# A change to a kernel

A Trainium2 kernel in raw Bass. Each change is traced through the code before it is run; then its result is given, and at the end why.

## The inputs

From the reference program:

~~~python
kernel_name = 'mk_prb_d1_jaxref_r8_6c5516'
~~~

The reference program's inputs, by name, type and shape:

~~~text
L0_attn_hidden_states: float32 [4, 1024, 128]
L0_attn_Wq: float32 [128, 128]
L0_attn_bq: float32 [128]
L0_attn_Wk: float32 [32, 128]
L0_attn_bk: float32 [32]
L0_attn_Wv: float32 [32, 128]
L0_attn_bv: float32 [32]
L0_attn_Wo: float32 [128, 128]
L0_attn_bo: float32 [128]
L0_ffn_w_gate: int32 [384, 128]
L0_ffn_w_up: int32 [384, 128]
L0_ffn_w_down: int32 [128, 384]
~~~

## The kernel

This version passes the check below. Parts that the changes do not touch are left out, as marked.

~~~python
import itertools
from contextlib import ExitStack
import concourse.bass as bass
from concourse import mybir
F32 = mybir.dt.float32
BF16 = mybir.dt.bfloat16
I32 = mybir.dt.int32
ALU = mybir.AluOpType
ACT = mybir.ActivationFunctionType
AX = mybir.AxisListType
B, T, D = 4, 1024, 128
H, G = 16, 4
HD = D // H
KV = H // G
HID = 384
P = 128
W = 512
NT = T // P
NTT = B * NT
NG = B * KV
PARTS = 3
# ... lines 22 to 25 left out
PAIRS = G // 2
NH = T // W
HT = NT // NH
STEPS = NH * NT
HW = W // 2
SLOTS = 2
HU = G * HT * 2
AU = NH * HU
PER = AU // STEPS
LEAD = 48
# ... lines 36 to 38 left out
SG = G * STEPS
CH = T * B // NG
CT = CH // P
FC = HID // P
VC = 32
SCALE = HD ** -0.5
DEQUANT = 1.0 / 127.0
EPS = 1e-5
C_S0, C_Q, C_S1 = 0, 2 * D, 3 * D
C_V = C_S1 + 2 * 64
C_O = C_V + 32
C_ALL = C_O + D
B_S0, B_S1, B_Q, B_V = 0, 2, 4, 5
ORDER = (0, 1, 3, 7, 6, 4, 2, 5)
ROTATED = (1, 3, 5, 7, 0, 2, 4, 6)
# ... lines 54 to 67 stand in the diff
          10: (GATE, 2), 11: (UP, 2), 13: (NEG_T, 0), 16: (CTX, 1)}
FOR_NEXT = ((GATE, 0), (UP, 0), (GATE, 1), (UP, 1), (GATE, 2), (UP, 2), (NEG_T, 0))
MIDDLE = (GATE, UP, DOWN, PROJ)
OUTS = 2 * B
def output_steps(u):
    return {9: (STAGE, u), 12: (PROJ, 2 * u), 14: (PROJ, 2 * u + 1)}
OUT_AT = {KV * (b + 1) + 1 + h: output_steps(2 * b + h) for b in range(B - 1) for h in range(2)}
# ... lines 75 to 77 left out
def step_order(g, s):
    units = [(MAX, n) for n in range(PER * s + LEAD, PER * (s + 1) + LEAD) if g < NG - 1 or n < AU]
# ... lines 80 to 83 left out
def group_order(g):
    if g < 0:
        return [(MAX, AU + LEAD + i) for i in range(PER)]
# ... lines 87 to 92 left out
def unit(a):
    h, r = divmod(a, AU // NH)
# ... lines 95 to 112 left out
def attention_swiglu(nc, x, wf, wi, biases, bo, tables, tables_last, identity, select, out):
# ... lines 114 to 117 left out
    with ExitStack() as ctx:
        def sb(name, shape, dt=F32):
            return ctx.enter_context(nc.sbuf_tensor(name, shape, dt))
        def sem(name):
            return ctx.enter_context(nc.semaphore(name))
        def sems(name, n=2):
            return [sem(f"{name}{i}") for i in range(n)]
# ... lines 125 to 127 left out
        wf_sb = sb("wf_sb", [P, C_ALL])
        wi_sb = sb("wi_sb", [P, 3 * HID], I32)
        w_ffn = sb("w_ffn", [P, 3 * HID])
# ... lines 131 to 135 left out
        xn_T = sb("xn_T", [P, B * T])
        ctx_all = sb("ctx_all", [P, NT, NG, G * HD])
        v_all = sb("v_all", [P, NT, NG, HD])
# ... lines 139 to 149 left out
        neg_max = sb("neg_max", [P, 2 * 2, PARTS, PAIRS * HT], BF16)
        neg_max_T = sb("neg_max_T", [PARTS * G * HT, P], BF16)
        th = sb("th", [P, FC, CH])
        gu = sb("gu", [P, FC, 2 * CH])
        gated = sb("gated", [P, FC, CH])
        hid = sb("hid", [P, FC, CH])
        rec = sb("rec", [P, NH, HT, G])
        stats = sb("stats", [P, NTT, 6])
        mv = sb("mv", [P, NTT, 2])
        sums = sb("sums", [P, 2, NT])
        centre = sb("centre", [P, NT])
        ve = sb("ve", [P, NTT])
        sd = sb("sd", [P, NTT])
        rc = sb("rc", [P, NTT])
        nw = sb("nw", [P, NTT])
        rstd = sb("rstd", [P, NTT])
        shift = sb("shift", [P, NTT])
        xn = sb("xn", [P, B, NT, D])
        t1, t2 = (probs[:, 0, 2 * i:2 * i + 2, :].rearrange("p a c -> p (a c)") for i in range(2))
        rot, res = (ctx_all[:, i * NT // 2:(i + 1) * NT // 2, :, :].rearrange("p t g c -> p (t g c)")[:, 0:T]
                    for i in range(2))
        part = sb("part", [P, 2, PARTS, T], BF16)
        v_T = sb("v_T", [P, T])
        raw = [sb("raw0", [P, 2, T])[:, :, :],
               xn[:, 0:2, :, :].rearrange("p n t d -> p n (t d)"),
               xn[:, 2:4, :, :].rearrange("p n t d -> p n (t d)"), sb("raw", [P, 2, T])[:, :, :]]
        ctx_T = v_T
# ... lines 177 to 183 stand in the diff
            return banks[:, 4 + (slot - LEAD - 1) % FIRST_RING, :]
        def first_slot(a):
            return a + (a > NEG_BEHIND)
# ... lines 187 to 193 stand in the diff
        w_later_in = sem("w_later_in")
        const_in = sem("const_in")
        ffn_in = sem("ffn_in")
        ones_set = sem("ones_set")
        ones_done = sem("ones_done")
        stat = sem("stat")
        sum_done = sem("sum_done")
        eps_done = sem("eps_done")
        rope_last_in = sem("rope_last_in")
        sd_done = sem("sd_done")
# ... lines 204 to 208 left out
        xnt_done = sem("xnt_done")
        proj_ps = sem("proj_ps")
        rope_mul = sem("rope_mul")
        rope_sum = sem("rope_sum")
# ... lines 213 to 219 stand in the diff
        q_dma = sems("q_dma", B)
        k_stored = sems("k_stored")
        q_stored_too = sems("q_stored_too")
        vt_ps = sem("vt_ps")
        vt_done = sem("vt_done")
        v_ps = sem("v_ps")
        v_done = sem("v_done")
        w_done = sem("w_done")
# ... lines 228 to 230 left out
        select_done = sem("select_done")
        twin_in = sems("twin_in", B)
        bo_added = sem("bo_added")
        qa_loaded = sems("qa_loaded")
        qc_loaded = sems("qc_loaded")
# ... lines 236 to 247 left out
        ffn_up = sem("ffn_up")
        gu_done = sem("gu_done")
# ... lines 250 to 266 left out
        end_T_done = sem("end_T_done")
        NEG = 4
        NEG_ROWS = PARTS * PAIRS * HT
        Q_STEPS = 7
# ... lines 271 to 277 stand in the diff
        def normalise(eng, ops, b, done, halves=1):
            for t in range(NT):
                n = b * NT + t
                last = ops.tensor_scalar(xn[:, b, t, :], y_all[:, n, :], rstd[:, n:n + 1], shift[:, n:n + 1],
                                         ALU.mult, ALU.add)
                if (t + 1) % (NT // halves) == 0:
                    last.then_inc(done, 1)
        HALF = [slice(h * W, (h + 1) * W) for h in range(2)]
        END = [slice(i * HW, (i + 1) * HW) for i in range(2)]
        END_T = HT // 2
        @block.sync
        def _(sp):
            def load_x(b, tiles):
                sp.dma_start(y_all[:, b * NT + tiles.start:b * NT + tiles.stop, :],
                             x[b].rearrange("(t p) d -> p t d", p=P)[:, tiles, :]).then_inc(x_in[b], 16)
            load_x(0, slice(0, NT))
            load_x(1, slice(0, HT))
            for b in range(2, B):
                load_x(b, slice(0, NT))
            sp.dma_start(wf_sb[:, C_Q:C_ALL], wf[:, C_Q:C_ALL]).then_inc(w_later_in, 16)
            sp.dma_start(rope_last[:, :, :], tables_last).then_inc(rope_last_in, 16)
            def load_k(g, k_buf, loaded):
                for e in range(2):
# ... lines 301 to 304 left out
                    sp.dma_start(k_buf[e * E_ROWS:e * E_ROWS + MAX_ROW, :], rows).then_inc(loaded, 16)
            def load_q(g, q_buf, loaded):
                for e in range(2):
# ... lines 308 to 312 left out
                    rows = slice(e * E_ROWS, e * E_ROWS + MAX_ROW)
                    if q_buf in qa:
                        sp.dma_start(q_buf[rows, :, :], heads).then_inc(loaded, 16)
                    else:
                        for h in range(NH):
                            sp.dma_start(q_buf[rows, h, :, :], heads[:, :, h * W:(h + 1) * W]).then_inc(loaded, 16)
# ... lines 319 to 321 left out
            def load_neg(g, h, par):
                sp.wait_ge(neg_T_done, NH * g + h + 1)
                for e in range(2):
                    rows = qc[par][e * E_ROWS + MAX_ROW:e * E_ROWS + SCORE_ROW, h, :, :]
                    sp.dma_start(rows.rearrange("n a c -> n (a c)"),
                                 neg_max_T[e * NEG_ROWS:(e + 1) * NEG_ROWS, :]).then_inc(neg_loaded, 16)
            def store_first(n):
                for i, (in_k, in_q) in enumerate(BLOCKS):
                    if in_k == n:
                        sp.dma_start(k_rows[i, :, :], part[:, 0, n, :]).then_inc(k_stored[0], 16)
                    if in_q == n:
                        sp.dma_start(q_rows[0, i, :, :], part[:, 0, n, :]).then_inc(q_stored_too[0], 16)
            def store_last(n):
                for i, (in_k, in_q) in enumerate(BLOCKS):
                    if in_k == n:
                        sp.dma_start(k_later[:, i, :, :],
                                     part[G * HD:P, 1, n, :]).then_inc(k_stored[1], 16)
                    if in_q == n:
# ... lines 340 to 346 stand in the diff
            sp.wait_ge(select_done, 2 * (1 + PAIRS))
            for e in range(2):
                rows = slice(e * E_ROWS, e * E_ROWS + MAX_ROW)
                sp.dma_start(kc[0][rows, :], ka[0][rows, :]).then_inc(qc_loaded[0], 16)
                for h in range(NH):
# ... lines 352 to 359 stand in the diff
            sp.wait_ge(q_stored_too[0], BLOCK_DMAS)
            load_parts(1, qa[1], ka[1], qa_loaded[1])
            load_neg(0, 0, 0)
            for b in range(1, B):
                load_twins(b)
            def group(g, par, left):
                if left > 1:
                    sp.wait_ge(pv_done, STEPS * g + SLOTS)
                    load_parts(g + 1, qc[1 - par], kc[1 - par], qc_loaded[1 - par])
                load_neg(g, 1, par)
                if g == 0:
                    sp.wait_ge(q_step, Q_STEPS)
                    for n in range(PARTS):
                        store_last(n)
                if g == 1:
                    sp.wait_ge(k_stored[1], BLOCK_DMAS)
                    sp.wait_ge(q_stored_too[1], BLOCK_DMAS)
                if left > 2:
                    sp.wait_ge(a_ready, AU * (g + 1))
                    if (g + 2) % KV == 0:
                        sp.wait_ge(q_dma[(g + 2) // KV], BLOCK_DMAS)
# ... lines 381 to 385 left out
            for u in range(2 * OUTS):
                sp.wait_ge(o_done, u + 1)
                sp.dma_start(out[u // 4, (u % 4) * HW:(u % 4 + 1) * HW, :].rearrange("(t p) d -> p t d", p=P),
                             y_all[:, u * HT // 2:(u + 1) * HT // 2, :]).then_inc(out_stored, 16)
            sp.wait_ge(out_stored, 16 * 2 * OUTS)
        @block.gpsimd
        def _(pool):
            for i in range(2):
                for e in range(2):
                    nc.gpsimd.memset(kc[i][e * E_ROWS + 32:(e + 1) * E_ROWS, :], 1.0).then_inc(ones_set, 1)
            pool.wait_ge(ones_set, 4)
            pool.sem_inc(hid_done, FC)
# ... lines 398 to 407 stand in the diff
            for b in range(2, B):
                normalise(pool, nc.gpsimd, b, xn_done_pool)
# ... lines 410 to 416 stand in the diff
                    pool.wait_ge(twin_in[i], TWIN_DMAS)
                table = rope if i else rope_last
                nc.gpsimd.tensor_tensor(rows, rows, table[:, 0, :], ALU.mult).then_inc(q_step, 1)
                nc.gpsimd.tensor_tensor(twin, twin, table[:, 1, :], ALU.mult).then_inc(q_step, 1)
                pool.wait_ge(q_step, n + 2)
            def high_later(i):
                slot, n = (i + 1) % 2, Q_STEPS * i
                rows, twin = (raw[i][:, k, :] for k in range(2))
                nc.gpsimd.tensor_tensor(rows, rows, twin, ALU.add).then_inc(q_step, 1)
                if i in (1, 2):
                    pool.wait_ge(k_stored[i - 1], BLOCK_DMAS)
                    pool.wait_ge(q_stored_too[i - 1], BLOCK_DMAS)
                    pool.wait_ge(select_ps, 2 * (1 + PAIRS))
# ... lines 430 to 432 left out
                nc.gpsimd.tensor_copy(part[:, slot, 0, :], rows).then_inc(q_step, 1)
                pool.wait_ge(q_step, n + 4)
            def low_later(i):
                slot, n = (i + 1) % 2, Q_STEPS * i
                rows, twin = (raw[i][:, k, :] for k in range(2))
                nc.gpsimd.tensor_tensor(twin, rows, part[:, slot, 0, :], ALU.subtract).then_inc(q_step, 1)
                pool.wait_ge(q_step, n + 5)
                nc.gpsimd.tensor_copy(part[:, slot, 1, :], twin).then_inc(q_step, 1)
                pool.wait_ge(q_step, n + 6)
                nc.gpsimd.tensor_tensor(part[:, slot, 2, :], twin, part[:, slot, 1, :],
                                        ALU.subtract).then_inc(q_step, 1)
# ... lines 444 to 496 left out
            def store_later(b):
                for i, (_, n) in enumerate(BLOCKS):
                    pool.dma_start(q_rows[b, i, :, :], part[:, (b + 1) % 2, n, :]).then_inc(q_dma[b], 16)
# ... lines 500 to 524 left out
        def _(act):
            act.dma_start(ident[:, :], identity).then_inc(ident_in, 16)
            act.dma_start(wf_sb[:, 0:C_Q], wf[:, 0:C_Q]).then_inc(w_in, 16)
            act.dma_start(y_all[:, NT + HT:2 * NT, :],
                          x[1].rearrange("(t p) d -> p t d", p=P)[:, HT:NT, :]).then_inc(x_in[1], 16)
            act.dma_start(bias_sb[:, :], biases).then_inc(const_in, 16)
            act.dma_start(rope[:, :, :], tables).then_inc(const_in, 16)
            act.dma_start(select_sb[:, :], select.bitcast(BF16)).then_inc(select_in, 16)
            act.dma_start(wi_sb[:, :], wi).then_inc(ffn_in, 16)
            act.dma_start(bo_sb[:, :], bo.partition_broadcast(P)).then_inc(bo_in, 16)
            act.sem_inc(exp_done, G)
            def root(tiles, n):
                act.wait_ge(stat, n)
                nc.scalar.activation(sd[:, tiles], ve[:, tiles], ACT.Sqrt).then_inc(sd_done, 1)
# ... lines 539 to 545 stand in the diff
                nc.scalar.activation(part[:, 0, 0, HALF[h]], rot[:, HALF[h]], ACT.Copy).then_inc(part_hi, 1)
            def split_mid(h):
                act.wait_ge(part_res, h + 1)
                nc.scalar.activation(part[:, 0, 1, HALF[h]], res[:, HALF[h]], ACT.Copy).then_inc(part_mid, 1)
# ... lines 550 to 557 stand in the diff
                nc.scalar.activation(rows, select_bank(i), ACT.Copy).then_inc(select_done, 1)
            def copy_neg(g, h, ps):
                act.wait_ge(neg_T_ps, NH * g + h + 1)
                nc.scalar.activation(neg_max_T[:, :], ps.bitcast(BF16)[0:PARTS * G * HT, 0:P],
                                     ACT.Copy, scale=-1.0).then_inc(neg_T_done, 1)
            def copy_ctx_T(u, ps):
# ... lines 564 to 566 left out
                nc.scalar.activation(ctx_T[:, (u % 2) * W:(u % 2 + 1) * W], ps, ACT.Copy).then_inc(ctx_T_done, 1)
            def exps(g, s, heads):
                for j in heads:
                    if j == 0:
                        act.wait_ge(pv_done, STEPS * g + s + 1)
# ... lines 572 to 629 stand in the diff
            def group(g, left):
                slot = ring_slots(g)
                for s in range(1, STEPS + (left > 1)):
                    after = (g + (s + 1) // STEPS, (s + 1) % STEPS)
# ... lines 634 to 638 left out
                    for kind, n in todo:
                        if kind == GATE:
                            act.wait_ge(hid_done, FC * (g + 1) + n + 1)
                            act.wait_ge(ffn_up, 2 * (FC * (g + 1) + n) + 1)
                            nc.scalar.activation(th[:, n, :], bank(slot)[:, 0:CH], ACT.Tanh,
                                                 scale=0.5).then_inc(gu_done, 1)
                            nc.scalar.activation(gu[:, n, 0:CH], bank(slot)[:, 0:CH], ACT.Copy).then_inc(gu_done, 1)
                        if kind == UP:
                            act.wait_ge(ffn_up, 2 * (FC * (g + 1) + n) + 2)
                            nc.scalar.activation(gu[:, n, CH:2 * CH], bank(slot)[:, 0:CH],
                                                 ACT.Copy).then_inc(gu_done, 1)
# ... lines 650 to 654 left out
                    if more:
                        exps(*after, range(n_ahead, G))
                    if s % NT == NT - 1:
                        act.wait_ge(pv_done, STEPS * g + s + 1 + SLOTS)
                        if more:
                            nc.scalar.activation(acc_sb[:, s // NT, :], acc_ps[:, :], ACT.Copy).then_inc(acc_copied, 1)
                        else:
                            for i in range(2):
                                nc.scalar.activation(acc_sb[:, s // NT, END[i]], acc_ps[:, END[i]],
                                                     ACT.Copy).then_inc(end_copied, 1)
                if left == 1:
                    act.wait_ge(o_ps, 2 * (OUTS - 2))
                    for i in range(2):
                        act.wait_ge(end_T_ps, i + 1)
                        nc.scalar.activation(ctx_T[:, W + i * HW:W + (i + 1) * HW], bank(slot + 2 + i)[:, 0:HW],
                                             ACT.Copy).then_inc(end_T_done, 1)
            exps(0, 1, range(G))
# ... lines 672 to 674 left out
        def _(dve):
            dve.sem_inc(normed, 1)
            dve.sem_inc(acc_copied, 1)
            for i in range(2):
                nc.vector.memset(v_grp[i][:, :, :], 0.0)
            nc.vector.memset(neg_max[:, :, :, :], 0.0)
            nc.vector.memset(nought[:, :], 0.0)
# ... lines 682 to 698 stand in the diff
                nc.vector.reciprocal(rc[:, tiles], sd[:, tiles]).then_inc(newton, 1)
                dve.wait_ge(newton, n + 1)
                nc.vector.tensor_tensor(nw[:, tiles], ve[:, tiles], rc[:, tiles], ALU.mult).then_inc(newton, 1)
                dve.wait_ge(newton, n + 2)
                nc.vector.tensor_tensor(nw[:, tiles], nw[:, tiles], rc[:, tiles], ALU.mult).then_inc(newton, 1)
                dve.wait_ge(newton, n + 3)
                nc.vector.tensor_scalar(nw[:, tiles], nw[:, tiles], -0.5, 1.5, ALU.mult, ALU.add).then_inc(newton, 1)
                dve.wait_ge(newton, n + 4)
                nc.vector.tensor_tensor(rstd[:, tiles], nw[:, tiles], rc[:, tiles], ALU.mult).then_inc(newton, 1)
                dve.wait_ge(newton, n + 5)
                nc.vector.scalar_tensor_tensor(shift[:, tiles], mv[:, tiles, 0], -1.0, rstd[:, tiles], ALU.mult,
                                               ALU.mult).then_inc(rstd_done, 1)
            def rotate(h, n):
                dve.wait_ge(proj_ps, 2 * h + n + 1)
# ... lines 713 to 726 stand in the diff
                nc.vector.tensor_tensor(rot[:, HALF[h]], t1[:, HALF[h]], t2[:, HALF[h]], ALU.add)\
                    .then_inc(rope_sum, 1)
            def rest_of_high(h):
                dve.wait_ge(rope_sum, h + 1)
# ... lines 731 to 755 stand in the diff
                col = (j % 2 * PAIRS + j // 2) * HT + t
                nc.vector.tensor_reduce(out=mx[:, h, col, k:k + 1], in_=ps, op=ALU.max,
                                        axis=AX.X).then_inc(max_done, 1)
            def max_rows(g, h):
                dve.wait_ge(max_done, HU * (NH * g + h + 1))
                nc.vector.tensor_tensor(row_max[:, h, :], mx[:, h, :, 0], mx[:, h, :, 1],
                                        ALU.max).then_inc(row_done, 1)
            def maximum(g, a, ps):
                reduce_max(g, a, ps)
                if (a + 1) % HU == 0:
                    half = (a + 1) // HU - 1
                    dve.wait_ge(neg_step, NEG * (NH * g + half - 1))
                    max_rows(g + half // NH, half % NH)
            for a in range(LEAD):
                if a == 1:
                    root(slice(2 * NT, NTT), 2)
                reduce_max(0, a, first_bank(first_slot(a)))
                if a == HU - 1:
                    max_rows(0, 0)
            def add_ffn(g, t, ps):
                dve.wait_ge(bo_added, g // KV + 1)
                dve.wait_ge(ffn_down, CT * (g + 1) + t + 1)
                chunk = y_all[:, CT * g + t, :]
                nc.vector.tensor_tensor(chunk, chunk, ps[:, 0:D], ALU.add).then_inc(y_done, 1)
            def normalise_context(g, h, ps):
                ps = ps.rearrange("p (t j c) -> p t j c", t=HT, j=G)
# ... lines 782 to 784 left out
                nc.vector.tensor_tensor(context_half(g, h), ps[:, :, :, 0:HD],
                                        rec[:, h, :, :].unsqueeze(3).to_broadcast([P, HT, G, HD]),
                                        ALU.mult).then_inc(normed, 1)
            def normalise_end(i, ps):
                ps = ps[:, 0:HW].rearrange("p (t j c) -> p t j c", t=END_T, j=G)
                tiles = slice(i * END_T, (i + 1) * END_T)
                dve.wait_ge(end_ps, i + 1)
                nc.vector.reciprocal(rec[:, NH - 1, tiles, :], ps[:, :, :, HD]).then_inc(end_rec, 1)
# ... lines 793 to 796 left out
            def add_attention(u, ps):
                dve.wait_ge(o_ps, u + 1)
                piece = y_all[:, u * HT // 2:(u + 1) * HT // 2, :]
                nc.vector.tensor_tensor(piece, piece, ps[:, 0:HW].rearrange("p (t d) -> p t d", d=D),
                                        ALU.add).then_inc(o_done, 1)
# ... lines 802 to 817 left out
            for i in range(PER):
                maximum(0, LEAD + i, bank(i - PER))
# ... lines 820 to 822 left out
        def _(pe):
            pe.sem_inc(pv_done, SLOTS)
            pe.sem_inc(ffn_down, CT)
            def keep_busy(n):
                for _ in range(n):
                    nc.tensor.matmul(acc_ps[:, 0:P], ident[:, :], ident[:, :], start=True, stop=True)
            pe.wait_ge(ident_in, 16)
            keep_busy(IDLE_X)
            pe.wait_ge(w_in, 16)
            def transpose_xn(b, h):
                if b == 0:
                    pe.wait_ge(xn_done, h + 1)
                else:
# ... lines 836 to 849 stand in the diff
                    last = nc.tensor.matmul(s_ps[32 * b:32 * b + 32, n, h, :], wf_sb[:, c:c + 32],
                                            xn_T[:, b * T + h * W:b * T + (h + 1) * W], start=True, stop=True)
                return last
            for h in range(2):
                transpose_xn(0, h)
            for h in range(2):
                pe.wait_ge(xnt_done, h + 1)
                for n in range(2):
                    project(C_S0, 0, n, h).then_inc(proj_ps, 1)
            def replicate(h, n):
                if n == 0:
                    pe.wait_ge(part_hi, h + 1)
# ... lines 862 to 882 stand in the diff
                rows = slice(j % 2 * E_ROWS, j % 2 * E_ROWS + MAX_ROW)
                nc.tensor.matmul(ps, qa[par][rows, j // 2, t * P:(t + 1) * P],
                                 ka[par][rows, k * W:(k + 1) * W], start=True, stop=True).then_inc(a_ready, 1)
# ... lines 886 to 890 left out
            def scores(g, par, s, j):
                kt, h = s % NT, s // NT
                u = G * s + j
                if kt == 0 and j == 0:
                    pe.wait_ge(neg_loaded, (NH * g + h + 1) * 2 * 16)
                if score_before(g, u) is None:
                    pe.wait_ge(max_done, AU * g + AU - 1 + u - TAIL_U - 1)
                else:
                    pe.wait_ge(exp_done, SG * g + score_before(g, u) + 1 + G)
# ... lines 900 to 908 stand in the diff
                if a == HU:
                    pe.wait_ge(select_done, 2 * (1 + PAIRS))
                if a >= FIRST_RING:
                    pe.wait_ge(max_done, a + 1 - FIRST_RING + (NEG_BEHIND < a <= NEG_BEHIND + FIRST_RING))
                if a == NEG_BEHIND + FIRST_RING:
                    pe.wait_ge(neg_T_done, 1)
# ... lines 915 to 973 stand in the diff
                    pe.wait_ge(v_grp_done, g + 1)
                if kt == 0:
                    pe.wait_ge(acc_copied, NH * g + h + 1)
                pe.wait_ge(exp_done, SG * g + G * (s + 1) + G)
                for j in range(G):
                    last = nc.tensor.matmul(acc_ps[VC * j:VC * (j + 1), :], v_grp[par][:, kt, :],
                                            probs[:, s % SLOTS, j, :], start=(kt == 0), stop=(kt == NT - 1))
                last.then_inc(pv_done, 1)
            def ffn_down_proj(g, t, ps):
                pe.wait_ge(hid_done, FC * (g + 2))
                for c in range(FC):
                    last = nc.tensor.matmul(ps[:, 0:D], hid[:, c, t * P:(t + 1) * P],
                                            w_ffn[:, 2 * HID + c * D:2 * HID + (c + 1) * D],
                                            start=(c == 0), stop=(c == FC - 1))
                last.then_inc(ffn_down, 1)
            def transpose_context(g, h, ps):
                pe.wait_ge(acc_copied, NH * g + h + 2)
                for t in range(HT):
                    last = nc.tensor.transpose(ps[:, t * P:(t + 1) * P], acc_sb[:, h, t * P:(t + 1) * P],
                                               ident[:, :])
                last.then_inc(ctx_ps, 1)
            def transpose_stage(u, ps):
                b, h = u // 2, u % 2
                pe.wait_ge(normed, NH * (KV * b + KV - 1) + h + 2)
                for t in range(HT):
                    last = nc.tensor.transpose(ps[:, t * P:(t + 1) * P],
                                               ctx_all[:, h * HT + t, b * KV:(b + 1) * KV, :]
                                               .rearrange("p g c -> p (g c)"), ident[:, :])
                last.then_inc(ctx_T_ps, 1)
            def transpose_end(i, ps):
                pe.wait_ge(end_copied, i + 1)
                for t in range(END_T):
                    c = i * HW + t * P
                    last = nc.tensor.transpose(ps[:, t * P:(t + 1) * P], acc_sb[:, NH - 1, c:c + P], ident[:, :])
                last.then_inc(end_ps, 1)
            def stage_end(i, ps):
                pe.wait_ge(end_normed, i + 1)
                for t in range(END_T):
                    last = nc.tensor.transpose(ps[:, t * P:(t + 1) * P],
# ... lines 1013 to 1015 left out
            def project_out(u, ps):
# ... lines 1017 to 1020 left out
                for t in range(HT // 2):
                    c = u % 4 * HW + t * P
                    last = nc.tensor.matmul(ps[:, t * D:(t + 1) * D], ctx_T[:, c:c + P], wf_sb[:, C_O:C_O + D],
# ... lines 1024 to 1046 left out
            def take(g, par, slot, order, before):
                last = slot_before(g, slot)
# ... lines 1049 to 1082 left out
            def group(g, pair, par, left):
                order, before = group_order(g), group_order(g - 1)
# ... lines 1085 to 1118 left out
def kernel(**inputs):
# ... lines 1120 to 1131 left out
    def sets(q, k):
        first, last = np.concatenate([q[:FIRST_Q * HD], k]), q[FIRST_Q * HD:]
# ... lines 1134 to 1139 left out
    tiles = [np.concatenate([q] + [k] * (B - 1)) for q, k in (last[0:2], last[2:4])]
# ... lines 1141 to 1170 left out
~~~

## The check

Each version is built for the chip and then run in the instruction-level simulator with its race detector on. The run must end, and the outputs must be finite and agree with the reference within bounds. A version can fail by a data race, a semaphore race, a deadlock, NaN or inf, wrong values, a read of memory that it has not written, or a refusal by the build. The simulator fills memory that was never written with NaN and refuses most reads of bytes that still belong to an earlier tile. The race detector takes semaphore waits and drains, with what follows from them, as order. Queue order serves between TensorE's matmuls and transposes, except in the row-tile case below; on another engine it does not order a compute instruction's write after an earlier compute instruction's read, whatever the distance. It also counts as data races, when nothing orders them, two engines on one PSUM bank and 32-partition quadrant, reads included; two matmuls from different row tiles of one tiling mode into one bank and quadrant; and two Pool instructions in which different Q7 cores both read or both write the same 16 partitions, the cores being counted from each operand's start partition. A wait on an engine's compute instruction covers its earlier compute instructions. Most reads of SBUF or PSUM bytes last written under another tensor's name are refused, padding included.

## Change 1, to the kernel above

~~~diff
--- before.py
+++ after.py
@@ -54,14 +54,12 @@
 TWINS = (((0, 5), (1, 6)), ((5, 6), (0, 1)), ((6, 7), (7, 8)), ((7, 8), (6, 7)))
 assert all(ORDER[r] == ROTATED[ORDER[w]] for ws, rs in TWINS for w, r in zip(range(*ws), range(*rs)))
 FIRST_Q = H - G
-PROJECTED = (0, 1, 2, 3)
 LATER_IN = {0: 1, 2: 2, 4: 3}
 BIAS_IN = {1: 2, 3: 3}
-assert len(PROJECTED) == B
-PE_XN, PE_FFN, PE_S1, PE_V = (2, 4, 10, 12, 14, 16), (5, 7, 9), (18, 20, 22, 24), (26, 28)
-PE_VT, PE_Q = (33, 35), (30, 32, 37, 39, 41, 43)
-IDLE_X, IDLE_PARTS = 20, (3, 3, 0, 4, 2, 4)
-NEG_BEHIND = HU + 4
+PE_XN, PE_FFN, PE_Q1, PE_V = (2, 4, 12, 14, 16, 18), 6, (8, 10), (20, 22)
+PE_S1, PE_VT, PE_Q = (24, 26, 28, 30), (32, 34), (36, 38, 40, 42)
+IDLE_X, IDLE_PARTS = 20, (3, 3, 0)
+NEG_BEHIND = HU + 5
 MAX, GATE, UP, DOWN, NEG_T, CTX, STAGE, PROJ = "max", "gate", "up", "down", "neg_T", "ctx", "stage", "proj"
 CTX_END, STAGE_END = "ctx_end", "stage_end"
 JOB_AT = {1: (DOWN, 0), 2: (DOWN, 1), 3: (GATE, 0), 4: (UP, 0), 5: (NEG_T, 1), 6: (GATE, 1), 7: (UP, 1), 8: (CTX, 0),
@@ -177,7 +175,8 @@
         acc_ps = ctx.enter_context(nc.psum_tensor("acc_ps", [P, W], F32))
         banks = ctx.enter_context(nc.psum_tensor("banks", [P, S_BANKS + RING, W], F32))
         s_ps = banks[:, 0:4, :].rearrange("p (n h) w -> p n h w", n=2)
-        xnt_banks = (banks[:, 0, :], acc_ps[:, :])
+        def xnt_bank(b, h):
+            return banks[:, 2 + h, :] if b == 1 else (banks[:, 0, :], acc_ps[:, :])[h]
         def bank(slot):
             return banks[:, ring_bank(slot), :]
         def first_bank(slot):
@@ -187,7 +186,7 @@
         def select_bank(i):
             return banks[:, (6, 4, 5, 1, 2, 3)[i], :]
         def first_ffn_bank(c):
-            return banks[:, (2, 3, 1)[c], :]
+            return (banks[:, 0, :], acc_ps[:, :], banks[:, 1, :])[c]
         x_in = sems("x_in", B)
         ident_in = sem("ident_in")
         w_in = sem("w_in")
@@ -213,7 +212,7 @@
         part_hi = sem("part_hi")
         part_res = sem("part_res")
         part_mid = sem("part_mid")
-        part_lo = sems("part_lo")
+        part_lo = sem("part_lo")
         q_ps = sem("q_ps")
         raw_done = sem("raw_done")
         q_step = sem("q_step")
@@ -271,7 +270,10 @@
         DMAS = 16 * 2 * 2
         DMAS_C = 16 * 2 * (NH + 1)
         BLOCK_DMAS = 16 * len(BLOCKS)
+        X_DMAS = (16, 32, 16, 16)
+        SUMS = 2 * HT + 2
         TWIN_DMAS = 16 * len(TWINS)
+        RAW_Q, RAW_LAST = {1: 1, 2: 4, 3: 5}, (2, 3)
         block = ctx.enter_context(nc.Block())
         def context_half(g, h):
             return ctx_all[:, h * HT:(h + 1) * HT, g, :].rearrange("p t (j d) -> p t j d", j=G)
@@ -340,7 +342,7 @@
                         sp.dma_start(q_last[:, i, :, :],
                                      part[0:G * HD, 1, n, :]).then_inc(q_stored_too[1], 16)
             def load_twins(b):
-                sp.wait_ge(raw_done, 2 + b)
+                sp.wait_ge(raw_done, RAW_Q[b])
                 for (w0, w1), (r0, r1) in TWINS:
                     sp.dma_start(raw[b][w0 * H:w1 * H, 1, :], raw[b][r0 * H:r1 * H, 0, :]).then_inc(twin_in[b], 16)
             sp.wait_ge(ones_set, 4)
@@ -352,8 +354,7 @@
                     sp.dma_start(qc[0][rows, h, :, :], qa[0][rows, :, h * W:(h + 1) * W]).then_inc(qc_loaded[0], 16)
             sp.wait_ge(part_hi, 2)
             sp.wait_ge(part_mid, 2)
-            for h in range(2):
-                sp.wait_ge(part_lo[h], 1)
+            sp.wait_ge(part_lo, 2)
             for n in range(PARTS):
                 store_first(n)
             sp.wait_ge(k_stored[0], BLOCK_DMAS)
@@ -398,10 +399,6 @@
             pool.wait_ge(ffn_in, 16)
             for n, scale in ((slice(0, 2 * HID), DEQUANT), (slice(2 * HID, 3 * HID), 0.5 * DEQUANT)):
                 nc.gpsimd.tensor_scalar(w_ffn[:, n], wi_sb[:, n], scale, None, ALU.mult).then_inc(w_done, 1)
-            pool.wait_ge(part_res, 1)
-            pool.wait_ge(part_mid, 1)
-            nc.gpsimd.tensor_tensor(part[:, 0, 2, HALF[0]], res[:, HALF[0]], part[:, 0, 1, HALF[0]],
-                                    ALU.subtract).then_inc(part_lo[0], 1)
             pool.wait_ge(rstd_done, 2)
             normalise(pool, nc.gpsimd, 1, xn_done_pool)
             pool.wait_ge(rstd_done, 3)
@@ -410,7 +407,7 @@
             def rotate_later(i):
                 n = Q_STEPS * i
                 rows, twin = (raw[i][:, k, :] for k in range(2))
-                pool.wait_ge(raw_done, 2 + i)
+                pool.wait_ge(raw_done, RAW_Q[i] if i else RAW_LAST[1])
                 if i == 0:
                     pool.wait_ge(rope_last_in, 16)
                 else:
@@ -539,7 +536,7 @@
             def copy_xn_T(b):
                 for h in range(2):
                     act.wait_ge(xnt_ps, 2 * b + h + 1)
-                    nc.scalar.activation(xn_T[:, b * T + h * W:b * T + (h + 1) * W], xnt_banks[h],
+                    nc.scalar.activation(xn_T[:, b * T + h * W:b * T + (h + 1) * W], xnt_bank(b, h),
                                          ACT.Copy).then_inc(xnt_done, 1)
             def split_high(h):
                 act.wait_ge(rope_sum, h + 1)
@@ -550,8 +547,9 @@
             def copy_later(i, n):
                 k = 0 if i else n
                 col = B_Q if i else B_S1 + n
-                act.wait_ge(q_ps, 2 + i if i else n + 1)
-                nc.scalar.activation(raw[i][:, k, :], s_ps[:, n, :, :].rearrange("p a c -> p (a c)"), ACT.Identity,
+                made = RAW_Q[i] if i else RAW_LAST[n]
+                act.wait_ge(q_ps, made)
+                nc.scalar.activation(raw[i][:, k, :], s_ps[:, i % 2 if i else 1 - n, :, :].rearrange("p a c -> p (a c)"), ACT.Identity,
                                      bias=bias_sb[:, col:col + 1]).then_inc(raw_done, 1)
             def copy_rows(i, rows):
                 act.wait_ge(select_ps, i + 1)
@@ -572,58 +570,65 @@
                     act.wait_ge(scores_ready, SG * g + G * s + j + 1)
                     nc.scalar.activation(probs[:, s % SLOTS, j, :], banks[:, score_bank(g, G * s + j), :], ACT.Exp,
                                          scale=SCALE).then_inc(exp_done, 1)
-            def root_later(tiles, made, n):
-                act.wait_ge(made, n)
-                nc.scalar.activation(sd[:, tiles], ve[:, tiles], ACT.Sqrt).then_inc(sd_done, 1)
+            def root_later(tiles, n, i):
+                act.wait_ge(eps_done, i)
+                root(tiles, n)
             def sum_tiles(b):
-                act.wait_ge(x_in[b], 32)
-                for t in range(NT):
+                k, n = (b - 1) * HT, (b - 1) * SUMS
+                act.wait_ge(x_in[b], X_DMAS[b])
+                for t in range(HT):
                     nc.scalar.activation(xn[:, b, t, :], y_all[:, b * NT + t, :], ACT.Identity,
-                                         accum_out=sums[:, 0, t:t + 1]).then_inc(sum_done, 1)
-                act.wait_ge(sum_done, NT)
-                nc.scalar.activation(centre[:, :], sums[:, 0, :], ACT.Copy, scale=-1.0 / D).then_inc(sum_done, 1)
-                nc.scalar.activation(mv[:, b * NT:(b + 1) * NT, 0], sums[:, 0, :], ACT.Copy,
+                                         accum_out=sums[:, 0, k + t:k + t + 1]).then_inc(sum_done, 1)
+                act.wait_ge(sum_done, n + HT)
+                nc.scalar.activation(centre[:, k:k + HT], sums[:, 0, k:k + HT], ACT.Copy,
+                                     scale=-1.0 / D).then_inc(sum_done, 1)
+                nc.scalar.activation(mv[:, b * NT:b * NT + HT, 0], sums[:, 0, k:k + HT], ACT.Copy,
                                      scale=1.0 / D).then_inc(sum_done, 1)
-            def sum_squares(b):
-                act.wait_ge(sum_done, NT + 2)
-                for t in range(NT):
+            def sum_squares(b, tiles):
+                k = (b - 1) * HT
+                act.wait_ge(sum_done, (b - 1) * SUMS + HT + 2)
+                for t in tiles:
                     nc.scalar.activation(xn[:, b, t, :], y_all[:, b * NT + t, :], ACT.Square,
-                                         bias=centre[:, t:t + 1], accum_out=sums[:, 1, t:t + 1]).then_inc(sum_done, 1)
+                                         bias=centre[:, k + t:k + t + 1],
+                                         accum_out=sums[:, 1, k + t:k + t + 1]).then_inc(sum_done, 1)
             root(slice(0, NT), 2 * NT + 1)
             sum_tiles(1)
+            sum_squares(1, range(HT))
             copy_xn_T(0)
-            sum_squares(1)
+            root_later(slice(NT, 2 * NT), 3 * NT + 2, 1)
+            sum_tiles(2)
             split_high(0)
+            sum_squares(2, range(HT // 2))
             split_mid(0)
-            root_later(slice(NT, 2 * NT), eps_done, 1)
+            sum_squares(2, range(HT // 2, HT))
+            split_high(1)
             copy_rows(0, ka[0][:, HALF[0]])
-            split_high(1)
             copy_rows(1, qa[0][:, 0, HALF[0]])
             split_mid(1)
             copy_rows(2, qa[0][:, 1, HALF[0]])
             copy_rows(3, ka[0][:, HALF[1]])
             for i in range(PAIRS):
                 copy_rows(4 + i, qa[0][:, i, HALF[1]])
-            root(slice(2 * NT, NTT), 6 * NT + 2)
+            root_later(slice(2 * NT, NTT), 6 * NT + 3, 2)
             copy_xn_T(1)
             nc.scalar.preload_act_table(ACT.Exp)
             for c in range(FC):
                 act.wait_ge(ffn_up, 2 * (c + 1))
                 nc.scalar.activation(th[:, c, :], first_ffn_bank(c)[:, 0:CH], ACT.Tanh, scale=0.5).then_inc(gu_done, 1)
                 nc.scalar.activation(gu[:, c, :], first_ffn_bank(c), ACT.Copy).then_inc(gu_done, 2)
+            act.wait_ge(const_in, 32)
+            copy_later(1, 0)
             for b in range(2, B):
                 copy_xn_T(b)
-            act.wait_ge(const_in, 32)
-            for n in range(2):
-                copy_later(0, n)
             act.wait_ge(vt_ps, 1)
             nc.scalar.activation(v_T[:, :], s_ps[:, 0, :, :], ACT.Identity,
                                  bias=bias_sb[:, B_V:B_V + 1]).then_inc(vt_done, 1)
-            copy_later(1, 1)
+            for n in range(2):
+                copy_later(0, n)
             act.wait_ge(v_ps, 1)
-            nc.scalar.activation(v_all[:, :, :, :], s_ps[:, 0, :, :], ACT.Copy).then_inc(v_done, 1)
+            nc.scalar.activation(v_all[:, :, :, :], s_ps[:, 1, :, :], ACT.Copy).then_inc(v_done, 1)
             copy_neg(0, 0, first_bank(NEG_BEHIND + 1))
-            copy_later(2, 1)
+            copy_later(2, 0)
             copy_later(3, 0)
             act.wait_ge(rope_sum, 2)
             exps(0, 0, range(G))
@@ -682,17 +687,23 @@
             dve.drain()
             for i in range(2):
                 nc.vector.memset(v_grp[i][:, :, HD:HD + 1], 1.0).then_inc(ones_done, 1)
-            def token_stats(b):
-                dve.wait_ge(x_in[b], 16)
-                for n in range(b * NT, (b + 1) * NT):
+            def token_stats(tiles):
+                b = tiles.start // NT
+                dve.wait_ge(x_in[b], X_DMAS[b])
+                for n in tiles:
                     nc.vector.bn_stats(stats[:, n, :], y_all[:, n, :]).then_inc(stat, 1)
-            def aggregate(b, before):
-                dve.wait_ge(stat, before + NT)
-                for n in range(b * NT, (b + 1) * NT):
+            def aggregate(tiles, before):
+                dve.wait_ge(stat, before)
+                for n in tiles:
                     nc.vector.bn_aggr(mv[:, n, :], stats[:, n, :]).then_inc(stat, 1)
             def add_eps(tiles, before):
                 dve.wait_ge(stat, before)
                 nc.vector.tensor_scalar(ve[:, tiles], mv[:, tiles, 1], EPS, None, ALU.add).then_inc(stat, 1)
+            def add_eps_sums(b):
+                k = (b - 1) * HT
+                dve.wait_ge(sum_done, b * SUMS)
+                nc.vector.tensor_scalar(ve[:, b * NT:b * NT + HT], sums[:, 1, k:k + HT], 1.0 / D, EPS, ALU.mult,
+                                        ALU.add).then_inc(eps_done, 1)
             def root(tiles, i):
                 n = 5 * i
                 dve.wait_ge(sd_done, i + 1)
@@ -713,14 +724,16 @@
                 nc.vector.scalar_tensor_tensor((t1, t2)[n][:, HALF[h]], s_ps[:, n, h, :],
                                                bias_sb[:, B_S0 + n:B_S0 + n + 1], rope[:, n, HALF[h]], ALU.add,
                                                ALU.mult).then_inc(rope_mul, 1)
-            token_stats(0)
-            aggregate(0, 0)
+            token_stats(range(NT))
+            aggregate(range(NT), NT)
             add_eps(slice(0, NT), 2 * NT)
             root(slice(0, NT), 0)
             dve.wait_ge(rstd_done, 1)
             normalise(dve, nc.vector, 0, xn_done, halves=2)
-            token_stats(2)
-            aggregate(2, 2 * NT + 1)
+            token_stats(range(NT + HT, 2 * NT))
+            aggregate(range(NT + HT, 2 * NT), 2 * NT + 1 + HT)
+            add_eps_sums(1)
+            add_eps(slice(NT + HT, 2 * NT), 3 * NT + 1)
             dve.wait_ge(const_in, 32)
             def rope_half(h):
                 dve.wait_ge(rope_mul, 2 * (h + 1))
@@ -731,25 +744,28 @@
                 dve.wait_ge(part_hi, h + 1)
                 nc.vector.tensor_tensor(res[:, HALF[h]], rot[:, HALF[h]], part[:, 0, 0, HALF[h]],
                                         ALU.subtract).then_inc(part_res, 1)
+            def low(h):
+                dve.wait_ge(part_res, h + 1)
+                dve.wait_ge(part_mid, h + 1)
+                nc.vector.tensor_tensor(part[:, 0, 2, HALF[h]], res[:, HALF[h]], part[:, 0, 1, HALF[h]],
+                                        ALU.subtract).then_inc(part_lo, 1)
             rotate(0, 0)
             rotate(0, 1)
             rope_half(0)
             rotate(1, 0)
             rest_of_high(0)
             rotate(1, 1)
-            dve.wait_ge(sum_done, 2 * NT + 2)
-            nc.vector.tensor_scalar(ve[:, NT:2 * NT], sums[:, 1, :], 1.0 / D, EPS, ALU.mult, ALU.add)\
-                .then_inc(eps_done, 1)
+            low(0)
             rope_half(1)
             root(slice(NT, 2 * NT), 1)
             rest_of_high(1)
-            token_stats(3)
-            dve.wait_ge(part_res, 2)
-            dve.wait_ge(part_mid, 2)
-            nc.vector.tensor_tensor(part[:, 0, 2, HALF[1]], res[:, HALF[1]], part[:, 0, 1, HALF[1]],
-                                    ALU.subtract).then_inc(part_lo[1], 1)
-            aggregate(3, 4 * NT + 1)
-            add_eps(slice(2 * NT, NTT), 6 * NT + 1)
+            token_stats(range(2 * NT + HT, 3 * NT))
+            low(1)
+            aggregate(range(2 * NT + HT, 3 * NT), 3 * NT + 2 + HT)
+            token_stats(range(3 * NT, NTT))
+            aggregate(range(3 * NT, NTT), 5 * NT + 2)
+            add_eps_sums(2)
+            add_eps(slice(2 * NT + HT, NTT), 6 * NT + 2)
             def reduce_max(g, a, ps):
                 dve.wait_ge(a_ready, AU * g + a + 1)
                 h, j, t, k = unit(a % AU)
@@ -836,14 +852,21 @@
                     pe.wait_ge(xn_done_pool, b)
                 if b == 1 and h == 0:
                     pe.wait_ge(rope_mul, 1)
+                if b == 1:
+                    pe.wait_ge(select_done, 2 * (1 + PAIRS))
+                if b == 2:
+                    pe.wait_ge(gu_done, 3 * (h + 1))
                 if b >= 1:
                     pe.wait_ge(xnt_done, 2 * b + h - 1)
                 for t in range(HT):
-                    last = nc.tensor.transpose(xnt_banks[h][:, t * P:(t + 1) * P], xn[:, b, h * HT + t, :],
+                    last = nc.tensor.transpose(xnt_bank(b, h)[:, t * P:(t + 1) * P], xn[:, b, h * HT + t, :],
                                                ident[:, :])
                 last.then_inc(xnt_ps, 1)
             def project(c, b, n, h):
                 return nc.tensor.matmul(s_ps[:, n, h, :], wf_sb[:, c + n * D:c + (n + 1) * D],
+                                        xn_T[:, b * T + h * W:b * T + (h + 1) * W], start=True, stop=True)
+            def project_q(b, n, h):
+                return nc.tensor.matmul(s_ps[:, n, h, :], wf_sb[:, C_Q:C_Q + D],
                                         xn_T[:, b * T + h * W:b * T + (h + 1) * W], start=True, stop=True)
             def project_tiles(n, h, columns):
                 for b, c in enumerate(columns):
@@ -862,21 +885,33 @@
                 elif n == 1:
                     pe.wait_ge(part_mid, h + 1)
                 else:
-                    pe.wait_ge(part_lo[h], 1)
+                    pe.wait_ge(part_lo, h + 1)
                 for i in range(1 + PAIRS):
                     c = (PARTS * i + n) * P
                     last = nc.tensor.matmul(select_bank((1 + PAIRS) * h + i), select_sb[:, c:c + P],
                                             part[:, 0, n, HALF[h]], start=(n == 0), stop=(n == PARTS - 1))
                     if n == PARTS - 1:
                         last.then_inc(select_ps, 1)
+            def ffn_in(chunk, n, c, ps):
+                nc.tensor.matmul(ps, w_ffn[:, n * HID + c * P:n * HID + (c + 1) * P],
+                                 xn_T[:, chunk * CH:(chunk + 1) * CH], start=True, stop=True).then_inc(ffn_up, 1)
+            def first_ffn(c):
+                for n in range(2):
+                    ffn_in(0, n, c, first_ffn_bank(c)[:, n * CH:(n + 1) * CH])
             pe.wait_ge(xnt_done, 2)
             pe.wait_ge(select_in, 16)
             for h in range(2):
                 if h == 1:
                     pe.wait_ge(rope_mul, 2 * NH)
                 for n in range(PARTS):
-                    keep_busy(IDLE_PARTS[PARTS * h + n])
+                    if h == 0:
+                        keep_busy(IDLE_PARTS[n])
                     replicate(h, n)
+                    if h == 0 and n == PARTS - 1:
+                        pe.wait_ge(w_done, 1)
+                        first_ffn(0)
+                    if h == 1 and n == 0:
+                        first_ffn(1)
             def max_unit(par, a, ps):
                 h, j, t, k = unit(a)
                 t += h * HT
@@ -900,9 +935,6 @@
                 rows = slice(j % 2 * E_ROWS, j % 2 * E_ROWS + SCORE_ROW)
                 nc.tensor.matmul(banks[:, score_bank(g, u), :], kc[par][rows, kt * P:(kt + 1) * P],
                                  qc[par][rows, h, j // 2, :], start=True, stop=True).then_inc(scores_ready, 1)
-            def ffn_in(chunk, n, c, ps):
-                nc.tensor.matmul(ps, w_ffn[:, n * HID + c * P:n * HID + (c + 1) * P],
-                                 xn_T[:, chunk * CH:(chunk + 1) * CH], start=True, stop=True).then_inc(ffn_up, 1)
             for a in range(LEAD):
                 if a in (0, 2, 4):
                     pe.wait_ge(select_done, 2 + a // 2)
@@ -915,59 +947,65 @@
                 max_unit(0, a, first_bank(first_slot(a)))
                 if a in PE_XN:
                     transpose_xn(1 + PE_XN.index(a) // 2, PE_XN.index(a) % 2)
-                if a in PE_FFN:
-                    c = PE_FFN.index(a)
-                    if c == 0:
-                        pe.wait_ge(w_done, 1)
-                        pe.wait_ge(select_done, 2 * (1 + PAIRS))
-                    for n in range(2):
-                        ffn_in(0, n, c, first_ffn_bank(c)[:, n * CH:(n + 1) * CH])
-                if a in PE_S1:
-                    n, h = divmod(PE_S1.index(a), 2)
-                    if a == PE_S1[0]:
+                if a == PE_FFN:
+                    first_ffn(FC - 1)
+                if a in PE_Q1:
+                    h = PE_Q1.index(a)
+                    if h == 0:
                         pe.wait_ge(w_later_in, 16)
-                        pe.wait_ge(xnt_done, 2 * B)
-                        pe.wait_ge(gu_done, 3 * FC)
-                    c = C_S1 + 64 * n
-                    last = project_tiles(n, h, [c] + [c + 32] * (B - 1))
+                        pe.wait_ge(xnt_done, 4)
+                    last = project_q(1, 1, h)
                     if h == 1:
                         last.then_inc(q_ps, 1)
                 if a in PE_V:
                     h = PE_V.index(a)
                     if h == 0:
-                        pe.wait_ge(raw_done, 1)
+                        pe.wait_ge(xnt_done, 2 * B)
+                        pe.wait_ge(gu_done, 3 * FC)
                     last = project_tiles(0, h, [C_V] * B)
                     if h == 1:
                         last.then_inc(vt_ps, 1)
+                if a in PE_S1:
+                    n, h = divmod(PE_S1.index(a), 2)
+                    if h == 0 and n == 0:
+                        pe.wait_ge(raw_done, RAW_Q[1])
+                    if h == 0 and n == 1:
+                        pe.wait_ge(vt_done, 1)
+                    c = C_S1 + 64 * n
+                    last = project_tiles(1 - n, h, [c] + [c + 32] * (B - 1))
+                    if h == 1:
+                        last.then_inc(q_ps, 1)
                 if a in PE_VT:
                     h = PE_VT.index(a)
                     if h == 0:
                         pe.wait_ge(vt_done, 1)
+                        pe.wait_ge(raw_done, RAW_LAST[0])
                     for t in range(h * HT, (h + 1) * HT):
-                        last = nc.tensor.transpose(s_ps[:, 0, t // 4, t % 4 * P:(t % 4 + 1) * P],
+                        last = nc.tensor.transpose(s_ps[:, 1, t // 4, t % 4 * P:(t % 4 + 1) * P],
                                                    v_T[:, t * P:(t + 1) * P], ident[:, :])
                     if h == 1:
                         last.then_inc(v_ps, 1)
                 if a in PE_Q:
-                    b, h = 1 + PE_Q.index(a) // 2, PE_Q.index(a) % 2
-                    n = 1 if b < B - 1 else 0
-                    if h == 0:
-                        if b < B - 1:
-                            pe.wait_ge(raw_done, 1 + b)
-                        else:
-                            pe.wait_ge(v_done, 1)
-                    last = nc.tensor.matmul(s_ps[:, n, h, :], wf_sb[:, C_Q:C_Q + D],
-                                            xn_T[:, b * T + h * W:b * T + (h + 1) * W], start=True, stop=True)
+                    b, h = 2 + PE_Q.index(a) // 2, PE_Q.index(a) % 2
+                    if h == 0 and b == 2:
+                        pe.wait_ge(raw_done, RAW_LAST[1])
+                    if h == 0 and b == 3:
+                        pe.wait_ge(v_done, 1)
+                    last = project_q(b, b - 2, h)
                     if h == 1:
                         last.then_inc(q_ps, 1)
                 if a == NEG_BEHIND:
                     pe.wait_ge(max_done, a - 1)
                     transpose_neg(0, 0, first_bank(NEG_BEHIND + 1))
-            pe.wait_ge(raw_done, B + 1)
-            pe.wait_ge(w_done, 2)
-            pe.wait_ge(qc_loaded[0], DMAS_C)
-            for j in range(G):
-                scores(0, 0, 0, j)
+                if a >= LEAD - G:
+                    j = a - LEAD + G
+                    if j == 0:
+                        pe.wait_ge(raw_done, RAW_Q[2])
+                        pe.wait_ge(w_done, 2)
+                        pe.wait_ge(qc_loaded[0], DMAS_C)
+                    if j == 2:
+                        pe.wait_ge(raw_done, RAW_Q[3])
+                    scores(0, 0, 0, j)
             def weigh(g, par, s):
                 kt, h = s % NT, s // NT
                 if s == 0:
~~~

### Trace

1. The hunks, in order.
- Constants: the `PE_*` schedules move, `IDLE_PARTS` has three entries, `NEG_BEHIND` goes 36 → 37.
- `xnt_bank(b, h)`: b=1 uses banks 2, 3; the others use bank 0 and `acc_ps`.
- `first_ffn_bank`: bank 0, `acc_ps`, bank 1.
- `part_lo` becomes one semaphore; `X_DMAS`, `SUMS`, `RAW_Q`, `RAW_LAST` are new; SP waits follow them.
- Pool loses its `part[:, 0, 2, HALF[0]]` subtraction; its `raw_done` waits are renumbered.
- ACT: `copy_later` banks, statistics for the first half of b=1 and b=2, new order.
- DVE: the remaining statistics, `add_eps_sums`, `low(h)`.
- PE: new waits in `transpose_xn`, FFN pieces between replications, new projection banks, first scores inside the LEAD loop.

2. Statistics counts. Here NT=8, HT=4, SUMS=10. DVE `stat`: 8 after `token_stats(range(8))`, 16 after aggregation, 17 after eps. Tiles 12..15 bring 21; `aggregate` waits 2*8+1+4=21 and reaches 25; `add_eps(..., 25)` gives 26. ACT's `root_later(..., 3 * NT + 2, 1)` waits 26. Tiles 20..23: 30, wait 30, then 34. Tiles 24..31: 42, wait 42, then 50. The eps wait is 50, giving 51, and ACT waits 6*8+3=51. All agree.

3. Are the half-statistics complete? ACT on b=1 makes 4 sums, 2 copies and 4 squares, so `sum_done`=10; `add_eps_sums(1)` waits 10. For b=2 the waits are 14, 16 and 20, in that order, on increments from one engine. `sums` and `centre` columns are 0:4 and 4:8. `ve[:, 8:12]` and `ve[:, 16:20]` come from sums, `ve[:, 12:16]` and `ve[:, 20:32]` from `mv`: every tile is covered. `shift` reads `mv[..., 0]`, which ACT wrote before sum_done 10 or 20. `x_in[1]` gets two DMAs, and 32 is waited on. ACT's scratch in `xn[:, b, 0:4]` is overwritten by Pool only after `rstd_done` 2 or 3, which follows these waits.

4. Can the prologue deadlock? ACT: sums and squares for b=1, `copy_xn_T(0)`, `root_later` (stat 26, eps 1), sums for b=2, `split_high(0)`. DVE reaches 26 before any rotate and needs only sum_done 10, which precedes `copy_xn_T(0)`. Then DVE: `rotate(0,*)`, `rope_half(0)`, `rotate(1,0)`, `rest_of_high(0)` on part_hi 1, `rotate(1,1)`, `low(0)` on part_mid 1, `rope_half(1)`. ACT's `split_mid(0)` needs part_res 1, already made. `split_high(1)` needs rope_sum 2, after `low(0)`. `copy_rows(0)` needs select_ps 1, from PE after part_lo 1. `split_mid(1)` needs part_res 2, after DVE's `root(..., 1)` on sd_done 2, issued long before. `low(1)` waits part_mid 2. There is no cycle.

5. `low` reads `res` and `part[:, 0, 1]` after part_res h+1 and part_mid h+1, and writes `part[:, 0, 2, HALF[h]]`. PE waits `part_lo` h+1, SP waits 2. The increments now come from one engine, so the count identifies the half. The removed Pool block takes no other wait that its neighbours need: `rstd_done` 2 follows anyway.

6. PSUM reuse before the max loop. `first_ffn(0)` writes bank 0, last read by `rotate(0, 0)`. PE has no direct wait on it there, but `replicate(0, 0)` waited part_hi 1, after rope_sum 1, after rope_mul 2: ordered. Its weights are covered by `w_done` 1; the Pool reaches that on ffn_in alone. `first_ffn(1)` writes `acc_ps`, whose xnt copy is covered by xnt_done 2, and `keep_busy` no longer runs at h=1. Two matmuls share one bank with start set: the second clears bits and not data, as the Trainium skill's PSUM page states, so columns 0:256 stay. The local `def ffn_in` shadows the semaphore only inside the PE function, whose printed lines do not wait on that semaphore.

7. Loop, a=2..18. At a=2 and 4, b=1 goes to banks 2, 3; select banks 4 and 5 sat there, and `select_done` 6 is awaited. ACT's six row copies need only replications already issued. Pool's `xn_done_pool` 1 needs rstd_done 2, made earlier. At a=6 `first_ffn(2)` takes bank 1, select bank 3, freed by the same wait. At a=8 and 10 `project_q(1, 1, h)` takes banks 2, 3 after xnt_done 4. At a=12 and 14 bank 0 and `acc_ps` are taken after gu_done 3 and 6; each chunk adds 1+2, so 3 means both reads ended. For b=3 the waits are xnt_done 5 and 6. DVE's `root(..., 2)` at a=1 needs sd_done 3, which ACT reaches after select_done 6; PE gets there by itself.

8. The `q_ps`/`raw_done` numbering. q_ps: 1 for Q of b=1 (a=10), 2 and 3 for S1 n=0, 1 (a=26, 30), 4 and 5 for Q of b=2, 3 (a=38, 42). ACT copies in that order, so raw_done is 1, 2, 3, 4, 5, matching `RAW_Q` {1:1, 2:4, 3:5} and `RAW_LAST` (2, 3). Banks: S1 n is in `s_ps[:, 1 - n]` and read there; Q of b is in `s_ps[:, b - 2]` for 2, 3 and read at `i % 2`, 0 and 1.

9. Later bank handoffs. V at a=20 into banks 0, 1: xnt_done 8, gu_done 9. S1 n=0 at 24 into 2, 3: raw_done 1. S1 n=1 at 28 into 0, 1: vt_done. V transpose at 32 into 2, 3: raw_done 2, and ACT reads `s_ps[:, 1]`. Q2 at 36 into 0, 1: raw_done 3. Q3 at 40 into 2, 3: v_done. Each names the last reader.

10. Is the earlier write of `raw[1]` safe? It covers `xn[:, 0]`, read only by b=0 transposes; the twin DMA writes `xn[:, 1]`, read by b=1 transposes at a=2, 4. q_ps 1 at a=10 follows these on PE, whose matmuls complete in order. `raw[2]` is written after q_ps 4, past every transpose. Safe.

11. NEG_BEHIND 37: slot 38 shares a bank with slot 35 if FIRST_RING is 3, as select banks 6, 4, 5 suggest; wait `max_done` 36 covers unit 35. At a=38 the wait is 37, covering unit 36. At a=40 `neg_T_done` 1 is required; ACT's preceding work ends with v_ps at a=34, so `copy_neg` can run.

12. Scores at a=44..47. Could they need units not yet issued? The None branch and `score_before` lie in left-out lines; the initial `exp_done` increment of G likely serves the first scores. Banks 0, 1 are free at raw_done 4, banks 2, 3 at 5.

13. Forecast: every count and handoff closes. The riskiest new access is `first_ffn(0)` on bank 0, closed through `pe.wait_ge(part_hi, h + 1)`; the unseen remainder is score and Pool ordering. The version is expected to pass.

Verdict before the run: it passes the check (chance of passing: 86 in 100).

### Result

The version passed the check. It also gave the right result on a Trainium2 chip.

## Why change 1 passed

A near version failed with a data race:

~~~text
PsumBankConflict: PSUM bank conflict (core 0): Activation READ(banks) and the earlier PE WRITE(banks) both use PSUM bank 1, partitions 0-31, and nothing orders them: the earlier instruction is PE instruction #134 and engine Activation is only synchronized with PE instructions through #131.
Prior Instruction I-6767 :  PE Matmult wait:S[vt_done]>=1 out=[dt.float32@banks_set:[[3584, 32], [1, 512]]] in=[dt.float32@xn_T_set:[[4096, 128], [1, 512]], dt.float32@wf_sb_set+448:[[672, 128], [1, 32]]] start_tensor_calc=True stop_tensor_calc=True tile_size=(128, 32) tile_position=(0, 0) 
[cut]
~~~

From that version to this one:

~~~diff
--- before.py
+++ after.py
@@ -550,5 +550,5 @@
                 made = RAW_Q[i] if i else RAW_LAST[n]
                 act.wait_ge(q_ps, made)
-                nc.scalar.activation(raw[i][:, k, :], s_ps[:, made % 2 if made > 1 else 1, :, :].rearrange("p a c -> p (a c)"), ACT.Identity,
+                nc.scalar.activation(raw[i][:, k, :], s_ps[:, i % 2 if i else 1 - n, :, :].rearrange("p a c -> p (a c)"), ACT.Identity,
                                      bias=bias_sb[:, col:col + 1]).then_inc(raw_done, 1)
             def copy_rows(i, rows):
~~~

The projections were rearranged over two bank pairs, so each `copy_later` must read the pair its own matmuls wrote. PE writes `project_tiles(1 - n, h, ...)`: S1 n=0 goes to `s_ps[:, 1]` and n=1 to `s_ps[:, 0]`. ACT reads `s_ps[:, i % 2 if i else 1 - n, :, :]`, the same pair; for i=1, 2, 3 it reads 1, 0, 1, where `project_q` wrote.

The near version read `made % 2 if made > 1 else 1`. For i=0, n=0, `made` is 2, so ACT read `s_ps[:, 0]`. ACT then waits only for q_ps 2, while PE writes S1 n=1 into that pair once `vt_done` is 1. Nothing orders the two.

The message fits: `wf_sb_set+448` is 384 + 64, S1 n=1, the wait is `S[vt_done]>=1`, and the output at offset 0 is `banks[:, 0]`. It is likely called bank 1 because `acc_ps` is allocated first. For i=1, 2, 3 both formulas agree; for i=0 they are swapped.

The deciding rule is the Trainium skill's PSUM page: two engines on one bank and quadrant at once collide. The message applies it. The near version on a chip: not run.

The trace in hindsight. Step 8 decided it: it matched q_ps and raw_done values 1 to 5 and the pair read for i=0, 2 and 3, the expression the near version had wrong. Step 9 closed the reuse waits.

Step 6 has a small false statement: "the Pool reaches that on ffn_in alone"; `pool.wait_ge(ones_set, 4)` stands ahead, met by the Pool's own four memsets. The conclusion holds. Step 4's "needs only sum_done 10" leaves out sd_done 1, which DVE's first `root` waits for; ACT's first `root` makes it before its sums, so there is still no cycle.

Step 11 guessed FIRST_RING as 3, and step 12 guessed `score_before` and the score banks; those lines are left out. Step 12 is wrong that the None branch lies there too: its wait on `max_done` is printed in `scores`, and what is left out is `score_before` and `TAIL_U`. The pass settles that no race or deadlock arose there in the simulator, and the chip result was right; neither confirms the guessed values.

To carry over. When projections are moved between PSUM banks, compute for every call the pair the matmul writes and the pair the copy reads: the completion wait covers PE only through that matmul, and a wrong index can meet a later PE write.
